# A change to a kernel

A Trainium2 kernel in raw Bass. Each change is traced through the code before it is run; then its result is given, and at the end why.

## The inputs

The reference program's inputs, by name, type and shape:

~~~text
x: float32 [16, 256, 256]
ctx_1024: float32 [16, 256, 256]
g_xattn: float32 [1]
g_ffn: float32 [1]
L0_xattn_W_kv: float32 [512, 256]
L0_xattn_b_kv: float32 [512]
L0_xattn_W_out: float32 [256, 256]
L0_xattn_b_out: float32 [256]
L0_ffn_gate_w: float32 [8, 256]
L0_ffn_w1: float32 [8, 256, 1024]
L0_ffn_w2: float32 [8, 1024, 256]
~~~

## The kernel

This version passes the check below. Parts that the changes do not touch are left out, as marked.

~~~python
from contextlib import ExitStack
import concourse.bass as bass
from concourse import mybir
def flamingo_gated_block_kernel(nc, x, ctx_in, g_xattn, g_ffn, W_kv, b_kv, W_out, b_out, gate_w, w1, w2, out):
    fp32 = mybir.dt.float32
    bf16 = mybir.dt.bfloat16
    f32r = mybir.dt.float32r
    u32 = mybir.dt.uint32
    ALU = mybir.AluOpType
    ACT = mybir.ActivationFunctionType
    AX = mybir.AxisListType
    B, T, D = x.shape
    E, _, F = w1.shape
    P = 128
    H = 16
    DK = D // H
    CAP = 2 * T // E
    G = 4
    BG = B // G
    J = T // P
    TG = BG * J
    DC = D // P
    FC = F // P
    PR = BG // 2
    HKS, HCS = (10, 11), (11, 12)
    HV, HP = max(HKS + HCS), H - min(HKS + HCS)
    EPS = 1e-5
    Q = 4
    FQ = F // Q
    NT = G * TG
    NE = G * E
    LAG = 2
    N0 = E + LAG
    R0 = BG * E
    heads = lambda t: (HKS, HCS)[t >= N0 - 1]
    assert 2 * CAP == P and TG == E and BG == 4
    x_t = x.rearrange("b (j p) c -> (b j) p c", p=P)
    c_t = ctx_in.rearrange("b (j p) c -> (b j) p c", p=P)
# ... lines 39 to 42 left out
    w1x_d = nc.dram_tensor("w1_parts", [E * Q, P, 2, DC, FQ], fp32).ap()
    xn_d = [nc.dram_tensor(f"xn_scratch{g}", [TG * P, D], fp32).ap() for g in range(G)]
    es = ExitStack()
    with es:
        def sb(name, shape, dt=fp32):
            return es.enter_context(nc.sbuf_tensor(name, shape, dt))
        def sb_overlaid(first, second):
            with nc.sbuf_tensor(*first) as one:
                pass
            return one, sb(*second)
        def sem(name):
            return es.enter_context(nc.semaphore(name))
        def sems(name, k):
            return [sem(f"{name}{i}") for i in range(k)]
        ident = sb("ident", [P, P])
# ... lines 58 to 60 left out
        tanh_g = sb("tanh_g", [P, 2])
# ... lines 62 to 64 left out
        woT = sb("woT", [P, DC, D])
        gwT = sb("gwT", [P, DC, E])
        bias_b = sb("bias_b", [3, 3 * D], bf16)
        xt = sb("xt", [P, 4, D])
        ct = sb("ct", [P, 2, D])
        ctT = sb("ctT", [P, DC, P])
        q = sb("q", [P, 2, D])
# ... lines 72 to 81 left out
        S = sb("S", [P, H * DK])
# ... lines 83 to 88 left out
        x2 = sb("x2", [P, 2, D])
        x_junk = sb("x_junk", [P, D])
        x_sum = sb("x_sum", [P, 1])
        x_mean = sb("x_mean", [P, 2])
        x_square = sb("x_square", [P, 1])
        x_shift = sb("x_shift", [P, 1])
        eps = sb("eps", [P, 1])
        st2 = sb("st2", [P, 6])
        mv2 = sb("mv2", [P, 2])
        ve = sb("ve", [P, 2])
        rs = sb("rs", [P, 2])
        xn = sb("xn", [P, 2, D])
        xnT = sb("xnT", [P, DC, P])
# ... lines 102 to 125 left out
        bank = [es.enter_context(nc.psum_tensor(f"bank{i}", [P, 512], fp32)) for i in range(8)]
        KV, S0, S1, HB, YB, XT = bank[0:2], bank[2], bank[3], bank[4:6], bank[6], bank[7]
        LB = HB + [YB, XT]
# ... lines 129 to 131 left out
        setup_t, setup_ev = sem("setup_t"), sem("setup_ev")
        bias_rows, bias_step, bias_moved = sem("bias_rows"), sem("bias_step"), sem("bias_moved")
        grec_ready, eps_ready, ve_set, shift_ready = sem("grec_ready"), sem("eps_ready"), sem("ve_set"), sem("shift_ready")
        x_loaded, c_loaded = sems("x_loaded", 4), sems("c_loaded", 2)
        ctT_psum, ctT_ready, kv_psum, kvs_ready = sem("ctT_psum"), sem("ctT_ready"), sem("kv_psum"), sem("kvs_ready")
        x_step, vex_ready, st_x2, mv_ready, ve_ready, rs_ready = (
            sem("x_step"), sem("vex_ready"), sem("st_x2"), sem("mv_ready"), sem("ve_ready"), sem("rs_ready"))
        q_ready, xn_ready = sem("q_ready"), sem("xn_ready")
# ... lines 140 to 143 left out
        coT_psum, coT_ready, wo_psum, x2_ready = sem("coT_psum"), sem("coT_ready"), sem("wo_psum"), sem("x2_ready")
        x2_stored, xn_stored = sems("x2_stored", 2), sems("xn_stored", 2)
        xnT_psum, xnT_ready, lg_psum, lg_ready = sem("xnT_psum"), sem("xnT_ready"), sem("lg_psum"), sem("lg_ready")
# ... lines 147 to 154 left out
        raw_loaded, high_made, low_psum, low_made, parts_stored = (
            sems("raw_loaded", Q), sem("high_made"), sem("low_psum"), sem("low_made"), sems("parts_stored", Q))
# ... lines 157 to 160 left out
        @block.sync
        def _(sp):
            def load_x(t):
                if t >= 4:
                    sp.wait_ge(x2_ready, t - 3)
                sp.dma_start(xt[:, t % 4, :], x_t[t]).then_inc(x_loaded[t % 4], 16)
            def load_c(t):
                if t >= 2:
                    sp.wait_ge(ctT_psum, t - 1)
                sp.dma_start(ct[:, t % 2, :], c_t[t]).then_inc(c_loaded[t % 2], 16)
            def store_x2(t):
                sp.wait_ge(x2_ready, t + 1)
                sp.dma_start(o_t[t], x2[:, t % 2, :]).then_inc(x2_stored[t % 2], 16)
            def store_xn(t):
                sp.wait_ge(xn_ready, t + 1)
                sp.dma_start(xn_d[t // TG][P * (t % TG):P * (t % TG) + P, :], xn[:, t % 2, :]).then_inc(xn_stored[t % 2], 16)
            def load_w1(n, k):
                if n > 0:
                    sp.wait_ge(h_psum, Q * (n - 1) + k + 1)
                sp.dma_start(w1in[:, k], w1x_d[Q * (n % E) + k]).then_inc(w1_loaded[k], 16)
            def load_raw(e, k):
                if e > 0:
                    sp.wait_ge(low_psum, Q * (e - 1) + k + 1)
                sp.dma_start(w1raw[:, k], w1_q[e, k]).then_inc(raw_loaded[k], 16)
            def store_parts(e, k):
                sp.wait_ge(low_made, Q * e + k + 1)
                sp.dma_start(w1x_d[Q * e + k], w1s[:, k].bitcast(fp32)).then_inc(parts_stored[k], 16)
            def load_w2(n):
                if n >= 2:
                    sp.wait_ge(y_psum, 2 * (n - 1))
                sp.dma_start(w2s[:, n % 2, :, :], w2_d[n % E]).then_inc(w2_loaded[n % 2], 16)
            sp.dma_start(con[0:1, 0:D], b_kv.rearrange("(o a n) -> o a n", o=1, a=2)[:, 0, :]).then_inc(setup_b, 16)
            sp.dma_start(co[0:1, 0:D], b_kv.rearrange("(o a n) -> o a n", o=1, a=2)[:, 1, :]).then_inc(setup_b, 16)
            sp.dma_start(bias_row[0:1, 2 * D:3 * D], b_out.rearrange("(o n) -> o n", o=1)).then_inc(setup_b, 16)
            load_c(0)
            for a in range(DC):
                sp.dma_start(wrow[:, 4 + a, :], W_out[P * a:P * (a + 1), :]).then_inc(rest_loaded, 16)
            sp.dma_start(gwrow[:, :], gate_w).then_inc(rest_loaded, 16)
            load_x(0)
            sp.dma_start(gates[:, 0:1], g_xattn.rearrange("(a n) -> a n", a=1).broadcast_to([P, 1])).then_inc(gates_loaded, 16)
            sp.dma_start(gates[:, 1:2], g_ffn.rearrange("(a n) -> a n", a=1).broadcast_to([P, 1])).then_inc(gates_loaded, 16)
            load_x(1)
            load_c(1)
            sp.wait_ge(bias_step, 5)
            for k in range(3):
                sp.dma_start(bias_b[k:k + 1, :], bias_pc[0:1, k, :]).then_inc(bias_moved, 16)
            load_c(2)
            load_x(2)
            for k in range(Q):
                load_raw(0, k)
            for e in range(2):
                load_w2(e)
            for s in range(NT + LAG + E + 1):
                n = s - N0
                if s + 3 < NT:
                    load_c(s + 3)
                if s == N0 - 1:
                    for k in range(Q):
                        sp.wait_ge(parts_stored[k], 16 * E)
                        load_w1(0, k)
                if 0 <= n and n + 1 < NE:
                    for k in range(2):
                        load_w1(n + 1, k)
                if s + 3 < NT:
                    load_x(s + 3)
                if s < E:
                    for k in range(2):
                        store_parts(s, k)
                        if s + 1 < E:
                            load_raw(s + 1, k)
                if 0 < s <= NT:
                    store_x2(s - 1)
                    store_xn(s - 1)
                if s < E:
                    for k in range(2, Q):
                        store_parts(s, k)
                        if s + 1 < E:
                            load_raw(s + 1, k)
                if 0 <= n and n + 1 < NE:
                    for k in range(2, Q):
                        load_w1(n + 1, k)
                if 1 <= n and n + 1 < NE:
                    load_w2(n + 1)
            for stored in x2_stored + xn_stored:
                sp.wait_ge(stored, 16 * NT // 2)
            for done in added:
                sp.wait_ge(done, 16 * NE)
        @block.gpsimd
        def _(pool):
            def share(heads, in0, in1, dst, n_tree, done):
                full = [P, heads, DK, DK]
                in0, in1 = in0.unsqueeze(1).broadcast_to(full), in1.unsqueeze(2).broadcast_to(full)
                pv = prod_p[:, 0:heads * DK * DK].rearrange("p (h a b) -> p h a b", a=DK, b=DK)
                pool.tensor_tensor(pv, in0, in1, ALU.mult).then_inc(prodp_s, 1)
                pool.wait_ge(prodp_s, n_tree + 1)
                src = prod_p[:, 0:heads * DK * DK].rearrange("p (r b) -> p r b", b=DK)
# ... lines 257 to 263 left out
            def rsqrt(n):
                if n < NT:
                    pool.wait_ge(vex_ready, n + 1)
                if n >= 3:
                    pool.wait_ge(ve_ready, n - 2)
                if n >= 1:
                    pool.wait_ge(q_ready, min(n, NT))
                if n >= 4:
                    pool.wait_ge(xn_ready, n - 3)
                pool.tensor_tensor(rs[:, :], ve[:, :], neg_half[:, :], ALU.pow).then_inc(rs_ready, 1)
            def scores(t):
                hk = heads(t)[0]
                qi = q[:, t % 2, :].rearrange("p (h d) -> p h d", d=DK)[:, hk:H, :]
                Kv = kvs[:, t % 2, 0:D].rearrange("p (t d) -> p t d", d=DK)
                pool.wait_ge(q_ready, t + 1)
                pool.wait_ge(kvs_ready, t + 1)
                if t > 0:
                    pool.wait_ge(Sc_ready, t)
                share(H - hk, Kv, qi, S[:, hk * DK:H * DK], 2 * t, Sp_done)
            def values(t):
                hc = heads(t)[1]
                Vv = kvs[:, t % 2, D:2 * D].rearrange("p (d t) -> p d t", t=DK)
                Ev = Ex[:, :].rearrange("p (h t) -> p h t", t=DK)[:, hc:H, :]
                pool.wait_ge(E_ready, t + 1)
                if t > 0:
                    pool.wait_ge(con_ready, t)
                share(H - hc, Vv, Ev, co[:, hc * DK:H * DK], 2 * t + 1, cop_done)
            def gather(n):
                g, e = n // E, n % E
                if e == 0:
                    pool.wait_ge(ids_ready, 2 * (g + 1))
                    for stored in xn_stored:
                        pool.wait_ge(stored, 16 * (TG // 2) * (g + 1))
                if n >= 2:
                    pool.wait_ge(xt_psum, n - 1)
                for p in range(PR):
                    pool.indirect_dma_start(out=xg[:, n % 2, p, :], out_offset=None, in_=xn_d[g][:, :],
                                            in_offset=bass.IndirectOffsetOnAxis(ap=ids[:, g % 2, p * E + e:p * E + e + 1], axis=0)
                                            ).then_inc(xg_loaded[n % 2][p], 16)
            def add_rows(n):
                g, e = n // E, n % E
                if e == 0:
                    for stored in x2_stored:
                        pool.wait_ge(stored, 16 * (TG // 2) * (g + 1))
                for p in range(PR):
                    pool.wait_ge(y_ready, 2 * n + p + 1)
# ... lines 310 to 313 left out
                                            in_=ys[:, n % 2, p, :], in_offset=None, element_offset=g * TG * P * D,
                                            compute_op=ALU.add).then_inc(added[p], 16)
            def rows_in(s):
                m = s - E
                if s >= N0 - 1 and m % E != 0 and m < NE:
                    gather(m)
            def first_rows_in(s):
                m = s - E - 1
                if s >= N0 - 1 and m % E == 0 and m < NE:
                    gather(m)
            def rows_out(s):
                if 0 <= s - N0 - 2 < NE:
                    add_rows(s - N0 - 2)
# ... lines 327 to 331 left out
            pool.wait_ge(ident_ready, 2)
            pool.tensor_scalar(minus_ident[:, :], ident[:, :], -1.0, None, ALU.mult).then_inc(minus_ready, 1)
            for beta in range(2):
                for p in range(PR):
# ... lines 336 to 342 left out
            rsqrt(1)
            for s in range(NT):
                scores(s)
                if s % TG != 1:
                    rows_in(s)
                rows_out(s)
                rsqrt(s + 2)
                first_rows_in(s)
                if s % TG == 1:
                    rows_in(s)
                values(s)
            rsqrt(NT + 2)
            for s in range(NT, N0 + NE + 2):
                first_rows_in(s)
                rows_in(s)
                rows_out(s)
        @block.vector
        def _(dve):
            def wait_apart(sem, value):
                dve.wait_ge(sem, value)
                dve.memset(spare[:, :], 0.0)
            def products(heads, in0, in1, dst, n, done):
                full = [P, heads, DK, DK]
                in0, in1 = in0.unsqueeze(1).broadcast_to(full), in1.unsqueeze(2).broadcast_to(full)
                pv = prod_v[:, 0:heads * DK * DK].rearrange("p (h a b) -> p h a b", a=DK, b=DK)
                dve.tensor_tensor(pv, in0, in1, ALU.mult).then_inc(prodv_s, 1)
                dve.wait_ge(prodv_s, n + 1)
                dve.tensor_reduce(dst, prod_v[:, 0:heads * DK * DK].rearrange("p (r b) -> p r b", b=DK), axis=AX.X, op=ALU.add).then_inc(done, 1)
            def stats(t):
                dve.wait_ge(x2_ready, t + 1)
                dve.bn_stats(st2[:, :], x2[:, t % 2, :]).then_inc(st_x2, 1)
                wait_apart(st_x2, t + 1)
                dve.bn_aggr(mv2[:, :], st2[:, :]).then_inc(mv_ready, 1)
                dve.wait_ge(mv_ready, t + 1)
                dve.tensor_scalar(ve[:, 1:2], mv2[:, 1:2], EPS, None, ALU.add).then_inc(ve_ready, 1)
            def make_xn(t):
                if t >= 2:
                    dve.wait_ge(xnT_psum, t - 1)
                    dve.wait_ge(xn_stored[t % 2], 16 * (t // 2))
                dve.wait_ge(rs_ready, t + 4)
                dve.tensor_scalar(xn[:, t % 2, :], x2[:, t % 2, :], mv2[:, 0:1], rs[:, 1:2], ALU.subtract, ALU.mult).then_inc(xn_ready, 1)
            def residual(t):
                dve.wait_ge(wo_psum, t + 1)
                if t >= 2:
                    dve.wait_ge(x2_stored[t % 2], 16 * (t // 2))
                dve.scalar_tensor_tensor(x2[:, t % 2, :], S0[:, 0:D], tanh_g[:, 0:1], xt[:, t % 4, :],
                                         ALU.mult, ALU.add).then_inc(x2_ready, 1)
            def tile(t):
                hk, hc = heads(t)
                kvp = KV[t % 2]
                row_max, row_rec = kvp[:, 0:H], kvp[:, H:2 * H]
                Kp = kvp[:, 0:D].rearrange("p (t d) -> p t d", d=DK)
                Vp = kvp[:, D:2 * D].rearrange("p (d t) -> p d t", t=DK)
                qi = q[:, t % 2, :].rearrange("p (h d) -> p h d", d=DK)[:, 0:hk, :]
                Ev = Ex[:, :].rearrange("p (h t) -> p h t", t=DK)
                dve.wait_ge(kvs_ready, t + 1)
                dve.wait_ge(q_ready, t + 1)
                products(hk, Kp, qi, S[:, 0:hk * DK], 2 * t, Sv_done)
                if t % TG == 1 and t > TG:
                    routes(t // TG - 1)
                if t > 0:
                    residual(t - 1)
                    stats(t - 1)
                dve.wait_ge(Sp_done, t + 1)
                dve.wait_ge(Sv_done, t + 1)
                Sv = S[:, :].rearrange("p (h t) -> p h t", t=DK)
                dve.reduce_max(row_max, Sv, AX.X).then_inc(mx_done, 1)
                dve.wait_ge(mx_done, t + 1)
                if t > 0:
                    dve.wait_ge(E_ready, t)
                dve.tensor_tensor(Sc[:, :].rearrange("p (h t) -> p h t", t=DK), Sv,
                                  row_max.unsqueeze(2).broadcast_to([P, H, DK]), ALU.subtract).then_inc(Sc_ready, 1)
                dve.wait_ge(E_ready, t + 1)
                dve.tensor_reduce(den[:, :], Ev, axis=AX.X, op=ALU.add).then_inc(den_done, 1)
                products(hc, Vp, Ev[:, 0:hc, :], co[:, 0:hc * DK], 2 * t + 1, cov_done)
                dve.wait_ge(den_done, t + 1)
                dve.reciprocal(row_rec, den[:, :]).then_inc(rden_done, 1)
                if t > 0:
                    make_xn(t - 1)
                if t % TG == 0 and t > 0:
                    gate_start(t // TG - 1)
                dve.wait_ge(rden_done, t + 1)
                dve.wait_ge(cop_done, t + 1)
                dve.wait_ge(cov_done, t + 1)
                if t > 0:
                    dve.wait_ge(coT_psum, t)
                dve.tensor_tensor(con[:, :].rearrange("p (h d) -> p h d", d=DK), co[:, :].rearrange("p (h d) -> p h d", d=DK),
                                  row_rec.unsqueeze(2).broadcast_to([P, H, DK]), ALU.mult).then_inc(con_ready, 1)
            v8 = lambda m: m[:, :, :, :].rearrange("p j b e -> p (j b) e")
            bc = lambda m: m[:, :].unsqueeze(2).broadcast_to([P, J * BG, E])
            def gate_start(g):
                dve.wait_ge(lg_ready, TG * (g + 1))
                dve.reduce_max(gmx[:, :], v8(lg), AX.X).then_inc(gstep, 1)
                dve.wait_ge(gstep, 3 * g + 1)
                dve.tensor_tensor(v8(lgs), v8(lg), bc(gmx), ALU.subtract).then_inc(gstep, 1)
            def gate_probs(g):
                dve.wait_ge(gexp_ready, g + 1)
                dve.reduce_sum(gsum[:, :], v8(pe_), AX.X).then_inc(gstep, 1)
                dve.wait_ge(gstep, 3 * g + 3)
                dve.reciprocal(grec[:, :], gsum[:, :]).then_inc(grec_ready, 1)
                dve.wait_ge(grec_ready, g + 1)
                dve.tensor_tensor(v8(pr), v8(pe_), bc(grec), ALU.mult).then_inc(pr_ready, 1)
# ... lines 445 to 474 left out
            def low_tokens(n):
                dve.wait_ge(xh_ready, n + 1)
                dve.tensor_tensor(xin[:, n % 2, 1].rearrange("p c n -> p (c n)"), XT[:, :],
                                  xin[:, n % 2, 0].rearrange("p c n -> p (c n)").bitcast(fp32), ALU.subtract).then_inc(xin_ready, 1)
# ... lines 479 to 509 left out
            for k in range(3):
                dve.tensor_copy(bias_pc[0:1, k, :], bias_row[0:1, :]).then_inc(bias_step, 1)
                dve.wait_ge(bias_step, 2 * k + 1)
                if k < 2:
                    dve.tensor_tensor(bias_row[0:1, :], bias_row[0:1, :], bias_pc[0:1, k, :], ALU.subtract).then_inc(bias_step, 1)
                    dve.wait_ge(bias_step, 2 * k + 2)
            dve.wait_ge(gates_tanh, 1)
            dve.wait_ge(base_ready, 1)
            for t in range(NT):
                tile(t)
                if t - N0 + 1 >= 0:
                    low_tokens(t - N0 + 1)
                if t % TG == 0 and t > 0:
                    gate_probs(t // TG - 1)
                    choose_tokens(t // TG - 1)
            residual(NT - 1)
            stats(NT - 1)
            make_xn(NT - 1)
            low_tokens(NT - N0 + 1)
            gate_start(G - 1)
            gate_probs(G - 1)
            choose_tokens(G - 1)
            routes(G - 1)
# ... lines 533 to 535 left out
        def _(act):
            def copy(dst, src, done):
                act.activation(dst, src, ACT.Copy).then_inc(done, 1)
            def take_ctT(t):
                act.wait_ge(ctT_psum, t + 1)
                copy(ctT[:, :, :].rearrange("p c t -> p (c t)"), S0[:, 0:D], ctT_ready)
            def take_kv(t):
                act.wait_ge(kv_psum, t + 1)
                if t >= 2:
                    act.wait_ge(cop_done, t - 1)
                copy(kvs[:, t % 2, :], KV[t % 2][:, :], kvs_ready)
            def exponentials(t):
                act.wait_ge(Sc_ready, t + 1)
                if t > 0:
                    act.wait_ge(cov_done, t)
                    act.wait_ge(cop_done, t)
                act.activation(Ex[:, :], Sc[:, :], ACT.Exp, scale=DK ** -0.5).then_inc(E_ready, 1)
            def take_coT(t):
                act.wait_ge(coT_psum, t + 1)
                copy(coT[:, :, :].rearrange("p c t -> p (c t)"), S1[:, 0:D], coT_ready)
            def x_stats(t):
                act.wait_ge(x_loaded[t % 4], 16 * (t // 4) + 16)
                act.activation(x_junk[:, :], xt[:, t % 4, :], ACT.Copy, accum_out=x_sum[:, :]).then_inc(x_step, 1)
                act.wait_ge(x_step, 3 * t + 1)
                act.activation(x_mean[:, t % 2:t % 2 + 1], x_sum[:, :], ACT.Copy, scale=-1.0 / D).then_inc(x_step, 1)
                act.wait_ge(x_step, 3 * t + 2)
                act.activation(x_junk[:, :], xt[:, t % 4, :], ACT.Square, bias=x_mean[:, t % 2:t % 2 + 1],
                               accum_out=x_square[:, :]).then_inc(x_step, 1)
                act.wait_ge(x_step, 3 * t + 3)
                if t > 0:
                    act.wait_ge(rs_ready, t)
                act.activation(ve[:, 0:1], x_square[:, :], ACT.Identity, bias=eps[:, :], scale=1.0 / D).then_inc(vex_ready, 1)
            def make_q(t):
                act.wait_ge(rs_ready, t + 1)
                act.activation(x_shift[:, :], x_mean[:, t % 2:t % 2 + 1], ACT.Copy, scale=rs[:, 0:1]).then_inc(shift_ready, 1)
                act.wait_ge(shift_ready, t + 1)
                if t >= 2:
                    act.wait_ge(Sv_done, t - 1)
                    act.wait_ge(Sp_done, t - 1)
                act.activation(q[:, t % 2, :], xt[:, t % 4, :], ACT.Identity, bias=x_shift[:, :], scale=rs[:, 0:1]).then_inc(q_ready, 1)
            def take_xnT(t):
                act.wait_ge(xnT_psum, t + 1)
                copy(xnT[:, :, :].rearrange("p c t -> p (c t)"), S1[:, 0:D], xnT_ready)
            def take_logits(t):
                act.wait_ge(lg_psum, t + 1)
                i = t % TG
                copy(lg[:, i % J, i // J, :], S1[:, D:D + E], lg_ready)
            def gate_exp(g):
                act.wait_ge(gstep, 3 * g + 2)
                act.activation(pe_[:, :, :, :].rearrange("p j b e -> p (j b e)"),
                               lgs[:, :, :, :].rearrange("p j b e -> p (j b e)"), ACT.Exp).then_inc(gexp_ready, 1)
            def take_xh(n):
                act.wait_ge(xt_psum, n + 1)
                copy(xin[:, n % 2, 0].rearrange("p c n -> p (c n)"), XT[:, :], xh_ready)
            def gelu(n, k):
                act.wait_ge(h_psum, Q * n + k + 1)
                act.activation(hT[:, n % 2, 2 * k:2 * k + 2, :].rearrange("p f n -> p (f n)"), HB[k % 2][:, :], ACT.Gelu).then_inc(h_ready, 1)
            def take_y(n):
                g, e = n // E, n % E
                act.wait_ge(y_psum, 2 * n + 2)
                if e == 0:
                    act.wait_ge(gts_ready, 2 * (g + 1))
                for p in range(PR):
                    if n >= 2:
                        act.wait_ge(added[p], 16 * (n - 1))
                    act.activation(ys[:, n % 2, p, :], YB[:, D * p:D * (p + 1)], ACT.Copy,
                                   scale=gts[:, g % 2, p * E + e:p * E + e + 1]).then_inc(y_ready, 1)
# ... lines 603 to 607 left out
            def take_low(e, k):
                act.wait_ge(low_psum, Q * e + k + 1)
                copy(w1s[:, k, 1], LB[k][:, :].rearrange("p (c f) -> p c f", c=DC), low_made)
            def split_w1(e, ks):
                for k in ks:
                    make_high(e, k)
                for k in ks:
                    take_low(e, k)
# ... lines 616 to 620 left out
            for c in range(DC):
# ... lines 622 to 624 left out
                act.activation(wkvT[:, c, D:2 * D].rearrange("p (d t) -> p t d", t=H),
                               src[:, D:2 * D].rearrange("p (t d) -> p t d", d=DK), ACT.Copy).then_inc(setup_ev, 1)
            for c in range(DC):
                act.wait_ge(setup_t, DC + c + 1)
                src = bank[5 + 2 * c]
                act.activation(woT[:, c, :], src[:, 0:D], ACT.Copy)
                act.activation(gwT[:, c, :], src[:, D:D + E], ACT.Copy).then_inc(setup_ev, 1)
            act.wait_ge(gates_loaded, 2 * 16)
            act.activation(tanh_g[:, :], gates[:, :], ACT.Tanh).then_inc(gates_tanh, 1)
            take_kv(0)
            take_ctT(1)
            act.wait_ge(eps_ready, 1)
            act.wait_ge(ve_set, 1)
            for t in range(2):
                x_stats(t)
                make_q(t)
            for s in range(N0 + NE + 1):
                n = s - N0
                if 0 < s <= NT:
                    take_coT(s - 1)
                if s + 1 < NT:
                    take_kv(s + 1)
                if 0 <= n < NE:
                    gelu(n, 0)
                    gelu(n, 1)
                if s + 2 < NT:
                    x_stats(s + 2)
                if s < E:
                    split_w1(s, (0, 1))
                if s < NT:
                    exponentials(s)
                if 0 <= n < NE:
                    gelu(n, 2)
                    gelu(n, 3)
                if 0 < s <= NT:
                    take_xnT(s - 1)
                if 0 <= n + 1 < NE:
                    take_xh(n + 1)
                if s + 2 < NT:
                    take_ctT(s + 2)
                if 0 < s <= NT:
                    take_logits(s - 1)
                if s < E:
                    split_w1(s, (2, 3))
                if s % TG == 0 and 0 < s <= NT:
                    gate_exp(s // TG - 1)
                if s + 2 < NT:
                    make_q(s + 2)
                if 0 <= n - 1 < NE:
                    take_y(n - 1)
        @block.tensor
        def _(pe):
            def transposes(dst, src, n):
                for c in range(n):
                    ins = pe.transpose(dst[:, P * c:P * (c + 1)], src[:, P * c:P * (c + 1)], ident[:, :])
                return ins
            def ctx_transposes(t):
                pe.wait_ge(c_loaded[t % 2], 16 * (t // 2) + 16)
                transposes(S0, ct[:, t % 2, :], DC).then_inc(ctT_psum, 1)
            def project_kv(t):
                pe.wait_ge(ctT_ready, t + 1)
                if t >= 2:
                    pe.wait_ge(cov_done, t - 1)
                for c in range(DC):
                    pe.matmul(KV[t % 2][:, :], ctT[:, c, :], wkvT[:, c, :], start=(c == 0), stop=False)
                if t == 0:
                    pe.wait_ge(bias_moved, 3 * 16)
                pe.matmul(KV[t % 2][:, :], ones_b[:, :], bias_b[:, 0:2 * D], start=False, stop=True).then_inc(kv_psum, 1)
            def co_transposes(t):
                pe.wait_ge(con_ready, t + 1)
                if t > 0:
                    pe.wait_ge(lg_ready, t)
                transposes(S1, con[:, :], DC).then_inc(coT_psum, 1)
            def project_out(t):
                pe.wait_ge(coT_ready, t + 1)
                for c in range(DC):
                    pe.matmul(S0[:, 0:D], coT[:, c, :], woT[:, c, :], start=(c == 0), stop=False)
                pe.matmul(S0[:, 0:D], ones_b[:, :], bias_b[:, 2 * D:3 * D], start=False, stop=True).then_inc(wo_psum, 1)
            def xn_transposes(t):
                pe.wait_ge(xn_ready, t + 1)
                transposes(S1, xn[:, t % 2, :], DC).then_inc(xnT_psum, 1)
            def logits(t):
                pe.wait_ge(xnT_ready, t + 1)
                for c in range(DC):
                    ins = pe.matmul(S1[:, D:D + E], xnT[:, c, :], gwT[:, c, :], start=(c == 0), stop=(c == DC - 1))
                ins.then_inc(lg_psum, 1)
# ... lines 711 to 716 left out
            def route_columns(g):
                pe.wait_ge(lists_ready, 2 * (g + 1))
                for v in range(2):
                    ins = pe.matmul(XT[:, T + R0 * v:T + R0 * (v + 1)], lists2[:, v].rearrange("r b s -> r (b s)"),
                                    ident[0:R0, 0:R0], start=True, stop=True)
                ins.then_inc(route_psum, 1)
            def token_transposes(n):
                if n >= 1:
                    pe.wait_ge(xin_ready, n)
                if n % E == 0:
                    pe.wait_ge(gts_ready, 2 * (n // E + 1))
                for p in range(PR):
                    pe.wait_ge(xg_loaded[n % 2][p], 16 * (n // 2 + 1))
                    for c in range(DC):
                        ins = pe.transpose(XT[:, D * c + P * p:D * c + P * (p + 1)], xg[:, n % 2, p, P * c:P * (c + 1)], ident[:, :])
                ins.then_inc(xt_psum, 1)
            def hidden(n, k):
                pe.wait_ge(w1_loaded[k], 16 * (n + 1))
                if k == 0:
                    pe.wait_ge(xin_ready, n + 1)
                if 4 * n + k >= 2:
                    pe.wait_ge(h_ready, 4 * n + k - 1)
                terms = [(c, w, x_) for c in range(DC) for w, x_ in ((0, 0), (0, 1), (1, 0))]
                for f in range(2):
                    for m, (c, w, x_) in enumerate(terms):
                        ins = pe.matmul(HB[k % 2][:, D * f:D * (f + 1)], w1in[:, k, w, c, P * f:P * (f + 1)].bitcast(f32r),
                                        xin[:, n % 2, x_, c, :], start=(m == 0), stop=(m == len(terms) - 1))
                ins.then_inc(h_psum, 1)
# ... lines 745 to 767 left out
            def low_part(e, k):
                pe.wait_ge(high_made, Q * e + k + 1)
                if e > 0:
                    pe.wait_ge(low_made, Q * (e - 1) + k + 1)
                pe.matmul(LB[k][:, :], ident[:, :], w1raw[:, k].rearrange("p c f -> p (c f)"), start=True, stop=False)
                pe.matmul(LB[k][:, :], minus_ident[:, :], w1s[:, k, 0].rearrange("p c f -> p (c f)"),
                          start=False, stop=True).then_inc(low_psum, 1)
# ... lines 775 to 786 left out
                pe.transpose(bank[5 + 2 * c][:, D:D + E], gwrow[:, cols], ident[0:E, 0:E]).then_inc(setup_t, 1)
            pe.wait_ge(setup_ev, DC)
            project_kv(0)
            ctx_transposes(1)
            pe.wait_ge(setup_ev, 2 * DC)
            pe.wait_ge(minus_ready, 1)
            for s in range(N0 + NE + 1):
                n = s - N0
                if 0 < s <= NT:
                    co_transposes(s - 1)
                if s + 1 < NT:
                    project_kv(s + 1)
                if s == N0 - 1:
                    pe.wait_ge(low_made, Q * E)
                if 0 < s <= NT:
                    project_out(s - 1)
                if s % TG == 1 and TG < s <= NT + 1:
                    prob_transposes(s // TG - 1)
                if 0 <= n < NE:
                    hidden(n, 0)
                    hidden(n, 1)
                if 0 <= n - 1 < NE:
                    outputs(n - 1, 0)
                if s < E:
                    for k in range(2):
                        low_part(s, k)
                if 0 <= n < NE:
                    hidden(n, 2)
                    hidden(n, 3)
                if s % TG == 1 and TG < s <= NT + 1:
                    route_columns(s // TG - 1)
                if 0 < s <= NT:
                    xn_transposes(s - 1)
                if 0 <= n + 1 < NE:
                    token_transposes(n + 1)
                if s + 2 < NT:
                    ctx_transposes(s + 2)
                if 0 < s <= NT:
                    logits(s - 1)
                if s < E:
                    for k in range(2, Q):
                        low_part(s, k)
                if 0 <= n - 1 < NE:
                    outputs(n - 1, 1)
_INS = ['x', 'ctx_1024', 'g_xattn', 'g_ffn', 'L0_xattn_W_kv', 'L0_xattn_b_kv', 'L0_xattn_W_out', 'L0_xattn_b_out',
        'L0_ffn_gate_w', 'L0_ffn_w1', 'L0_ffn_w2']
_OUTS = [((16, 256, 256), 'float32')]
def kernel(**inputs):
# ... lines 835 to 840 left out
    for name in _INS:
        a = _np.ascontiguousarray(inputs[name])
        arrays[f"in_{name}_dram"] = a
        args.append(nc.dram_tensor(f"in_{name}_dram", a.shape, _mybir.dt.from_np(a.dtype), kind="ExternalInput").ap())
    for i, (shape, dtype) in enumerate(_OUTS):
        dt = _mybir.dt.from_np(_np.dtype(dtype))
        args.append(nc.dram_tensor(f"out_{i}_dram", shape, dt, kind="ExternalOutput").ap())
# ... lines 848 to 852 left out
~~~

## The check

Each version is built for the chip and then run in the instruction-level simulator with its race detector on. The run must end, and the outputs must be finite and agree with the reference within bounds. A version can fail by a data race, a semaphore race, a deadlock, NaN or inf, wrong values, a read of memory that it has not written, or a refusal by the build. The simulator fills memory that was never written with NaN and refuses most reads of bytes that still belong to an earlier tile.

## Change 1, to the kernel above

~~~diff
--- before.py
+++ after.py
@@ -22,17 +22,19 @@
     DC = D // P
     FC = F // P
     PR = BG // 2
-    HKS, HCS = (10, 11), (11, 12)
-    HV, HP = max(HKS + HCS), H - min(HKS + HCS)
+    EARLY, LATE, ROUTING = (10, 11), (11, 12), (9, 10)
+    HV, HP = max(LATE), H - min(ROUTING)
     EPS = 1e-5
     Q = 4
     FQ = F // Q
     NT = G * TG
     NE = G * E
-    LAG = 2
+    LAG = 3
+    XB = 6
     N0 = E + LAG
     R0 = BG * E
-    heads = lambda t: (HKS, HCS)[t >= N0 - 1]
+    routing = lambda s: s % TG == 2 and s > TG
+    heads = lambda t: ROUTING if routing(t) else LATE if t >= N0 - 1 else EARLY
     assert 2 * CAP == P and TG == E and BG == 4
     x_t = x.rearrange("b (j p) c -> (b j) p c", p=P)
     c_t = ctx_in.rearrange("b (j p) c -> (b j) p c", p=P)
@@ -65,7 +67,7 @@
         woT = sb("woT", [P, DC, D])
         gwT = sb("gwT", [P, DC, E])
         bias_b = sb("bias_b", [3, 3 * D], bf16)
-        xt = sb("xt", [P, 4, D])
+        xt = sb("xt", [P, XB, D])
         ct = sb("ct", [P, 2, D])
         ctT = sb("ctT", [P, DC, P])
         q = sb("q", [P, 2, D])
@@ -95,6 +97,8 @@
         eps = sb("eps", [P, 1])
         st2 = sb("st2", [P, 6])
         mv2 = sb("mv2", [P, 2])
+        x2_mean = sb("x2_mean", [P, 2])
+        x2_shift = sb("x2_shift", [P, 1])
         ve = sb("ve", [P, 2])
         rs = sb("rs", [P, 2])
         xn = sb("xn", [P, 2, D])
@@ -132,7 +136,8 @@
         setup_t, setup_ev = sem("setup_t"), sem("setup_ev")
         bias_rows, bias_step, bias_moved = sem("bias_rows"), sem("bias_step"), sem("bias_moved")
         grec_ready, eps_ready, ve_set, shift_ready = sem("grec_ready"), sem("eps_ready"), sem("ve_set"), sem("shift_ready")
-        x_loaded, c_loaded = sems("x_loaded", 4), sems("c_loaded", 2)
+        shift2_ready, mean2_ready = sem("shift2_ready"), sem("mean2_ready")
+        x_loaded, c_loaded = sems("x_loaded", XB), sems("c_loaded", 2)
         ctT_psum, ctT_ready, kv_psum, kvs_ready = sem("ctT_psum"), sem("ctT_ready"), sem("kv_psum"), sem("kvs_ready")
         x_step, vex_ready, st_x2, mv_ready, ve_ready, rs_ready = (
             sem("x_step"), sem("vex_ready"), sem("st_x2"), sem("mv_ready"), sem("ve_ready"), sem("rs_ready"))
@@ -161,9 +166,9 @@
         @block.sync
         def _(sp):
             def load_x(t):
-                if t >= 4:
-                    sp.wait_ge(x2_ready, t - 3)
-                sp.dma_start(xt[:, t % 4, :], x_t[t]).then_inc(x_loaded[t % 4], 16)
+                if t >= XB:
+                    sp.wait_ge(x2_ready, t - XB + 1)
+                sp.dma_start(xt[:, t % XB, :], x_t[t]).then_inc(x_loaded[t % XB], 16)
             def load_c(t):
                 if t >= 2:
                     sp.wait_ge(ctT_psum, t - 1)
@@ -204,16 +209,16 @@
             sp.wait_ge(bias_step, 5)
             for k in range(3):
                 sp.dma_start(bias_b[k:k + 1, :], bias_pc[0:1, k, :]).then_inc(bias_moved, 16)
-            load_c(2)
             load_x(2)
+            load_x(3)
             for k in range(Q):
                 load_raw(0, k)
             for e in range(2):
                 load_w2(e)
-            for s in range(NT + LAG + E + 1):
+            for s in range(N0 + NE + 1):
                 n = s - N0
-                if s + 3 < NT:
-                    load_c(s + 3)
+                if s + 2 < NT:
+                    load_c(s + 2)
                 if s == N0 - 1:
                     for k in range(Q):
                         sp.wait_ge(parts_stored[k], 16 * E)
@@ -221,16 +226,15 @@
                 if 0 <= n and n + 1 < NE:
                     for k in range(2):
                         load_w1(n + 1, k)
-                if s + 3 < NT:
-                    load_x(s + 3)
+                if s + 4 < NT:
+                    load_x(s + 4)
                 if s < E:
                     for k in range(2):
                         store_parts(s, k)
                         if s + 1 < E:
                             load_raw(s + 1, k)
-                if 0 < s <= NT:
-                    store_x2(s - 1)
-                    store_xn(s - 1)
+                if 2 <= s <= NT + 1:
+                    store_xn(s - 2)
                 if s < E:
                     for k in range(2, Q):
                         store_parts(s, k)
@@ -239,6 +243,8 @@
                 if 0 <= n and n + 1 < NE:
                     for k in range(2, Q):
                         load_w1(n + 1, k)
+                if 0 < s <= NT:
+                    store_x2(s - 1)
                 if 1 <= n and n + 1 < NE:
                     load_w2(n + 1)
             for stored in x2_stored + xn_stored:
@@ -264,12 +270,12 @@
             def rsqrt(n):
                 if n < NT:
                     pool.wait_ge(vex_ready, n + 1)
-                if n >= 3:
-                    pool.wait_ge(ve_ready, n - 2)
+                if n >= 4:
+                    pool.wait_ge(ve_ready, n - 3)
                 if n >= 1:
                     pool.wait_ge(q_ready, min(n, NT))
-                if n >= 4:
-                    pool.wait_ge(xn_ready, n - 3)
+                if n >= 5:
+                    pool.wait_ge(xn_ready, n - 4)
                 pool.tensor_tensor(rs[:, :], ve[:, :], neg_half[:, :], ALU.pow).then_inc(rs_ready, 1)
             def scores(t):
                 hk = heads(t)[0]
@@ -314,12 +320,12 @@
                                             in_=ys[:, n % 2, p, :], in_offset=None, element_offset=g * TG * P * D,
                                             compute_op=ALU.add).then_inc(added[p], 16)
             def rows_in(s):
-                m = s - E
-                if s >= N0 - 1 and m % E != 0 and m < NE:
+                m = s - E - 2
+                if m >= 0 and m % E != 0 and m < NE:
                     gather(m)
             def first_rows_in(s):
-                m = s - E - 1
-                if s >= N0 - 1 and m % E == 0 and m < NE:
+                m = s - E - 2
+                if m >= 0 and m % E == 0 and m < NE:
                     gather(m)
             def rows_out(s):
                 if 0 <= s - N0 - 2 < NE:
@@ -343,19 +349,17 @@
             rsqrt(1)
             for s in range(NT):
                 scores(s)
-                if s % TG != 1:
-                    rows_in(s)
-                rows_out(s)
                 rsqrt(s + 2)
-                first_rows_in(s)
-                if s % TG == 1:
-                    rows_in(s)
-                values(s)
-            rsqrt(NT + 2)
-            for s in range(NT, N0 + NE + 2):
-                first_rows_in(s)
                 rows_in(s)
                 rows_out(s)
+                first_rows_in(s)
+                values(s)
+            for s in range(NT, N0 + NE + 2):
+                if s < NT + 2:
+                    rsqrt(s + 2)
+                rows_in(s)
+                rows_out(s)
+                first_rows_in(s)
         @block.vector
         def _(dve):
             def wait_apart(sem, value):
@@ -374,18 +378,15 @@
                 wait_apart(st_x2, t + 1)
                 dve.bn_aggr(mv2[:, :], st2[:, :]).then_inc(mv_ready, 1)
                 dve.wait_ge(mv_ready, t + 1)
+                if t >= 1:
+                    dve.wait_ge(rs_ready, t + 4)
                 dve.tensor_scalar(ve[:, 1:2], mv2[:, 1:2], EPS, None, ALU.add).then_inc(ve_ready, 1)
-            def make_xn(t):
-                if t >= 2:
-                    dve.wait_ge(xnT_psum, t - 1)
-                    dve.wait_ge(xn_stored[t % 2], 16 * (t // 2))
-                dve.wait_ge(rs_ready, t + 4)
-                dve.tensor_scalar(xn[:, t % 2, :], x2[:, t % 2, :], mv2[:, 0:1], rs[:, 1:2], ALU.subtract, ALU.mult).then_inc(xn_ready, 1)
+                dve.tensor_scalar(x2_mean[:, t % 2:t % 2 + 1], mv2[:, 0:1], -1.0, None, ALU.mult).then_inc(mean2_ready, 1)
             def residual(t):
                 dve.wait_ge(wo_psum, t + 1)
                 if t >= 2:
                     dve.wait_ge(x2_stored[t % 2], 16 * (t // 2))
-                dve.scalar_tensor_tensor(x2[:, t % 2, :], S0[:, 0:D], tanh_g[:, 0:1], xt[:, t % 4, :],
+                dve.scalar_tensor_tensor(x2[:, t % 2, :], S0[:, 0:D], tanh_g[:, 0:1], xt[:, t % XB, :],
                                          ALU.mult, ALU.add).then_inc(x2_ready, 1)
             def tile(t):
                 hk, hc = heads(t)
@@ -398,11 +399,8 @@
                 dve.wait_ge(kvs_ready, t + 1)
                 dve.wait_ge(q_ready, t + 1)
                 products(hk, Kp, qi, S[:, 0:hk * DK], 2 * t, Sv_done)
-                if t % TG == 1 and t > TG:
+                if routing(t):
                     routes(t // TG - 1)
-                if t > 0:
-                    residual(t - 1)
-                    stats(t - 1)
                 dve.wait_ge(Sp_done, t + 1)
                 dve.wait_ge(Sv_done, t + 1)
                 Sv = S[:, :].rearrange("p (h t) -> p h t", t=DK)
@@ -412,15 +410,21 @@
                     dve.wait_ge(E_ready, t)
                 dve.tensor_tensor(Sc[:, :].rearrange("p (h t) -> p h t", t=DK), Sv,
                                   row_max.unsqueeze(2).broadcast_to([P, H, DK]), ALU.subtract).then_inc(Sc_ready, 1)
+                if t > 0 and not routing(t):
+                    residual(t - 1)
                 dve.wait_ge(E_ready, t + 1)
                 dve.tensor_reduce(den[:, :], Ev, axis=AX.X, op=ALU.add).then_inc(den_done, 1)
                 products(hc, Vp, Ev[:, 0:hc, :], co[:, 0:hc * DK], 2 * t + 1, cov_done)
+                if t > 0 and routing(t):
+                    residual(t - 1)
+                if t > 0:
+                    stats(t - 1)
+                if 0 <= t - N0 + 1:
+                    low_tokens(t - N0 + 1)
+                if routing(t + 1):
+                    gate_start(t // TG - 1)
                 dve.wait_ge(den_done, t + 1)
                 dve.reciprocal(row_rec, den[:, :]).then_inc(rden_done, 1)
-                if t > 0:
-                    make_xn(t - 1)
-                if t % TG == 0 and t > 0:
-                    gate_start(t // TG - 1)
                 dve.wait_ge(rden_done, t + 1)
                 dve.wait_ge(cop_done, t + 1)
                 dve.wait_ge(cov_done, t + 1)
@@ -517,15 +521,13 @@
             dve.wait_ge(base_ready, 1)
             for t in range(NT):
                 tile(t)
-                if t - N0 + 1 >= 0:
-                    low_tokens(t - N0 + 1)
-                if t % TG == 0 and t > 0:
+                if routing(t + 1):
                     gate_probs(t // TG - 1)
                     choose_tokens(t // TG - 1)
             residual(NT - 1)
             stats(NT - 1)
-            make_xn(NT - 1)
             low_tokens(NT - N0 + 1)
+            low_tokens(NT - N0 + 2)
             gate_start(G - 1)
             gate_probs(G - 1)
             choose_tokens(G - 1)
@@ -554,12 +556,12 @@
                 act.wait_ge(coT_psum, t + 1)
                 copy(coT[:, :, :].rearrange("p c t -> p (c t)"), S1[:, 0:D], coT_ready)
             def x_stats(t):
-                act.wait_ge(x_loaded[t % 4], 16 * (t // 4) + 16)
-                act.activation(x_junk[:, :], xt[:, t % 4, :], ACT.Copy, accum_out=x_sum[:, :]).then_inc(x_step, 1)
+                act.wait_ge(x_loaded[t % XB], 16 * (t // XB) + 16)
+                act.activation(x_junk[:, :], xt[:, t % XB, :], ACT.Copy, accum_out=x_sum[:, :]).then_inc(x_step, 1)
                 act.wait_ge(x_step, 3 * t + 1)
                 act.activation(x_mean[:, t % 2:t % 2 + 1], x_sum[:, :], ACT.Copy, scale=-1.0 / D).then_inc(x_step, 1)
                 act.wait_ge(x_step, 3 * t + 2)
-                act.activation(x_junk[:, :], xt[:, t % 4, :], ACT.Square, bias=x_mean[:, t % 2:t % 2 + 1],
+                act.activation(x_junk[:, :], xt[:, t % XB, :], ACT.Square, bias=x_mean[:, t % 2:t % 2 + 1],
                                accum_out=x_square[:, :]).then_inc(x_step, 1)
                 act.wait_ge(x_step, 3 * t + 3)
                 if t > 0:
@@ -572,7 +574,16 @@
                 if t >= 2:
                     act.wait_ge(Sv_done, t - 1)
                     act.wait_ge(Sp_done, t - 1)
-                act.activation(q[:, t % 2, :], xt[:, t % 4, :], ACT.Identity, bias=x_shift[:, :], scale=rs[:, 0:1]).then_inc(q_ready, 1)
+                act.activation(q[:, t % 2, :], xt[:, t % XB, :], ACT.Identity, bias=x_shift[:, :], scale=rs[:, 0:1]).then_inc(q_ready, 1)
+            def make_xn(t):
+                act.wait_ge(rs_ready, t + 5)
+                act.wait_ge(mean2_ready, t + 1)
+                act.activation(x2_shift[:, :], x2_mean[:, t % 2:t % 2 + 1], ACT.Copy, scale=rs[:, 1:2]).then_inc(shift2_ready, 1)
+                act.wait_ge(shift2_ready, t + 1)
+                if t >= 2:
+                    act.wait_ge(xnT_psum, t - 1)
+                    act.wait_ge(xn_stored[t % 2], 16 * (t // 2))
+                act.activation(xn[:, t % 2, :], x2[:, t % 2, :], ACT.Identity, bias=x2_shift[:, :], scale=rs[:, 1:2]).then_inc(xn_ready, 1)
             def take_xnT(t):
                 act.wait_ge(xnT_psum, t + 1)
                 copy(xnT[:, :, :].rearrange("p c t -> p (c t)"), S1[:, 0:D], xnT_ready)
@@ -632,45 +643,52 @@
             act.wait_ge(gates_loaded, 2 * 16)
             act.activation(tanh_g[:, :], gates[:, :], ACT.Tanh).then_inc(gates_tanh, 1)
             take_kv(0)
-            take_ctT(1)
             act.wait_ge(eps_ready, 1)
             act.wait_ge(ve_set, 1)
             for t in range(2):
                 x_stats(t)
                 make_q(t)
+            x_stats(2)
             for s in range(N0 + NE + 1):
                 n = s - N0
+                if s + 1 < NT:
+                    take_ctT(s + 1)
+                if 0 <= n < NE:
+                    gelu(n, 0)
+                    gelu(n, 1)
+                if s < E:
+                    split_w1(s, (0, 1))
                 if 0 < s <= NT:
                     take_coT(s - 1)
                 if s + 1 < NT:
                     take_kv(s + 1)
-                if 0 <= n < NE:
-                    gelu(n, 0)
-                    gelu(n, 1)
-                if s + 2 < NT:
-                    x_stats(s + 2)
-                if s < E:
-                    split_w1(s, (0, 1))
-                if s < NT:
+                if 0 <= n + 1 < NE and not routing(s):
+                    take_xh(n + 1)
+                if s < NT and not routing(s):
                     exponentials(s)
+                if 2 <= s <= NT + 1:
+                    make_xn(s - 2)
                 if 0 <= n < NE:
                     gelu(n, 2)
                     gelu(n, 3)
-                if 0 < s <= NT:
-                    take_xnT(s - 1)
-                if 0 <= n + 1 < NE:
-                    take_xh(n + 1)
-                if s + 2 < NT:
-                    take_ctT(s + 2)
-                if 0 < s <= NT:
-                    take_logits(s - 1)
                 if s < E:
                     split_w1(s, (2, 3))
-                if s % TG == 0 and 0 < s <= NT:
-                    gate_exp(s // TG - 1)
+                if routing(s) and 0 <= n - 1 < NE:
+                    take_y(n - 1)
+                if 2 <= s <= NT + 1:
+                    take_xnT(s - 2)
+                    take_logits(s - 2)
+                if s + 3 < NT:
+                    x_stats(s + 3)
                 if s + 2 < NT:
                     make_q(s + 2)
-                if 0 <= n - 1 < NE:
+                if routing(s + 1) and s <= NT + 1:
+                    gate_exp(s // TG - 1)
+                if s < NT and routing(s):
+                    exponentials(s)
+                if 0 <= n + 1 < NE and routing(s):
+                    take_xh(n + 1)
+                if 0 <= n - 1 < NE and not routing(s):
                     take_y(n - 1)
         @block.tensor
         def _(pe):
@@ -680,6 +698,8 @@
                 return ins
             def ctx_transposes(t):
                 pe.wait_ge(c_loaded[t % 2], 16 * (t // 2) + 16)
+                if t >= 3:
+                    pe.wait_ge(x2_ready, t - 2)
                 transposes(S0, ct[:, t % 2, :], DC).then_inc(ctT_psum, 1)
             def project_kv(t):
                 pe.wait_ge(ctT_ready, t + 1)
@@ -787,46 +807,48 @@
                 pe.transpose(bank[5 + 2 * c][:, D:D + E], gwrow[:, cols], ident[0:E, 0:E]).then_inc(setup_t, 1)
             pe.wait_ge(setup_ev, DC)
             project_kv(0)
-            ctx_transposes(1)
             pe.wait_ge(setup_ev, 2 * DC)
             pe.wait_ge(minus_ready, 1)
             for s in range(N0 + NE + 1):
                 n = s - N0
+                if s + 1 < NT:
+                    ctx_transposes(s + 1)
+                if 0 <= n < NE:
+                    hidden(n, 0)
+                    hidden(n, 1)
+                if s < E:
+                    for k in range(2):
+                        low_part(s, k)
                 if 0 < s <= NT:
                     co_transposes(s - 1)
                 if s + 1 < NT:
                     project_kv(s + 1)
-                if s == N0 - 1:
-                    pe.wait_ge(low_made, Q * E)
                 if 0 < s <= NT:
                     project_out(s - 1)
-                if s % TG == 1 and TG < s <= NT + 1:
+                if routing(s) and s <= NT + 2:
+                    if s // TG == 1:
+                        pe.wait_ge(low_made, Q * E)
                     prob_transposes(s // TG - 1)
-                if 0 <= n < NE:
-                    hidden(n, 0)
-                    hidden(n, 1)
+                elif 0 <= n + 1 < NE:
+                    token_transposes(n + 1)
                 if 0 <= n - 1 < NE:
                     outputs(n - 1, 0)
-                if s < E:
-                    for k in range(2):
-                        low_part(s, k)
                 if 0 <= n < NE:
                     hidden(n, 2)
                     hidden(n, 3)
-                if s % TG == 1 and TG < s <= NT + 1:
-                    route_columns(s // TG - 1)
-                if 0 < s <= NT:
-                    xn_transposes(s - 1)
-                if 0 <= n + 1 < NE:
-                    token_transposes(n + 1)
-                if s + 2 < NT:
-                    ctx_transposes(s + 2)
-                if 0 < s <= NT:
-                    logits(s - 1)
                 if s < E:
                     for k in range(2, Q):
                         low_part(s, k)
-                if 0 <= n - 1 < NE:
+                if routing(s) and s <= NT + 2:
+                    if 0 <= n - 1 < NE:
+                        outputs(n - 1, 1)
+                    route_columns(s // TG - 1)
+                if 2 <= s <= NT + 1:
+                    xn_transposes(s - 2)
+                    logits(s - 2)
+                if routing(s) and s <= NT + 2:
+                    token_transposes(n + 1)
+                elif 0 <= n - 1 < NE:
                     outputs(n - 1, 1)
 _INS = ['x', 'ctx_1024', 'g_xattn', 'g_ffn', 'L0_xattn_W_kv', 'L0_xattn_b_kv', 'L0_xattn_W_out', 'L0_xattn_b_out',
         'L0_ffn_gate_w', 'L0_ffn_w1', 'L0_ffn_w2']
~~~

### Trace

1. The hunks, in diff order.
 - Constants: head splits, `LAG` 2→3 (N0 = 11), `XB` = 6, `routing`.
 - `xt` grows to 6 slots with `x_loaded`. New `x2_mean`, `x2_shift`, `shift2_ready` and `mean2_ready`.
 - SP: `load_x` uses XB, loads are reordered, `store_xn(s - 2)`, and `store_x2` comes later.
 - Pool: `rsqrt` waits are loosened by one; `rows_in` and `first_rows_in` are reindexed; the loop order changes.
 - DVE: `make_xn` is removed; `stats` gains a wait and writes `x2_mean`; `residual`, `stats`, `low_tokens` and `gate_start` move.
 - ACT: `make_xn` is added; the loop is reordered, with `take_xnT(s - 2)` and `take_logits(s - 2)`.
 - PE: `ctx_transposes` gains an `x2_ready` wait; the loop is reordered, with `xn_transposes(s - 2)` and `logits(s - 2)`.

2. Sizes: D = 256 and T = 256 give J = 2, TG = 8, E = 8, NT = 32, NE = 32. `routing` holds at s = 10, 18, 26, 34. `LATE` peaks at 12 and `ROUTING` bottoms at 9, so HV = 12 and HP = 7. The widest Pool share is 16 - 9 = 7 and the widest DVE share is 12, so both product buffers fit their names. The extra SBUF for `xt` is 2 KiB per partition, and for `x2_mean` and `x2_shift` a few words.

3. The `xt` ring. `load_x(t)` for t >= 6 waits `x2_ready >= t - 5`, which is residual(t - 6), the last reader of slot t % 6. `make_q(t - 6)` precedes that residual through the attention chain. `x_stats(t)` waits 16 * (t // 6) + 16, one DMA per slot turn. This closes.

4. Does ACT's `make_xn` read everything after it is written? It waits `mean2_ready >= t + 1`, so the `x2_mean` write of stats(t) has completed, and that follows x2(t) on DVE. It waits `rs_ready >= t + 5`, which is rsqrt(t + 4), and that waits `ve_ready >= t + 1`. `x2_shift` is rewritten only after rsqrt(t + 5), which waits `xn_ready >= t + 1`. The bias and scale operands are `[P, 1]` SBUF columns, legal for ScalarE.

5. Can residual(t + 2) overwrite `x2[:, t % 2]` while `make_xn(t)` still reads it? PE's `xn_transposes(t)` at s = t + 2 waits `xn_ready >= t + 1`. project_out(t + 2) comes later on PE, and residual waits for its `wo_psum`. The overwrite is ordered.

6. S0 sharing. At s, ctx_transposes(s + 1) waits `x2_ready >= s - 1`, which is residual(s - 2), the reader of project_out(s - 2). project_out(s - 1) follows project_kv(s + 1), which waits `ctT_ready >= s + 2`. The bank's users are ordered.

7. `ve` column 1. stats(t) waits `rs_ready >= t + 4` only for t >= 1. At t = 0, in tile(1), DVE writes `ve[:, 1:2]` with no `rs_ready` wait. rsqrt(3), issued by Pool at s = 1 after scores(1), reads `ve[:, :]`, and its `ve_ready` wait begins only at n = 4. Could another chain order the two? DVE has by then waited `Sp_done >= 2` (before rsqrt(3) on Pool), `E_ready >= 2` and `wo_psum >= 1`. exponentials(1) comes before ACT's first `rs_ready >= 4` wait, which is in x_stats(4). `cop_done >= 2` is waited only after stats(0). No printed line orders them. The column rsqrt(3) produces is not used, so values do not suffer, but it is an unordered pair.

8. S1 on PE, first trips. `co_transposes(t)` is untouched by the diff: `if t > 0: pe.wait_ge(lg_ready, t)`. `lg_ready` is incremented once per `take_logits`, so the value t needs logits 0 to t - 1 computed and taken. Before the change, logits(s - 1) ran at trip s, so co_transposes(s - 1) needed logits(s - 2) from trip s - 1.
 - After, s = 1: co_transposes(0) has no `lg_ready` wait. No logits are issued, because of `if 2 <= s <= NT + 1`.
 - s = 2: PE issues ctx_transposes(3), then low_part(2, 0) and low_part(2, 1), then co_transposes(1), which waits `lg_ready >= 1`.
 - `lg_ready` reaches 1 only by take_logits(0), which waits `lg_psum >= 1`, raised by logits(0).
 - logits(0) is issued by `logits(s - 2)` at s = 2, below co_transposes(1) in the same PE program.

9. Can anything release that wait? The sequence is PE's own program, and the wait stands in front of the matmuls that would satisfy it. The Trainium skill's page on the tensor engine says its matmuls start and complete in program order, with only weight loads pulled ahead, so logits(0) cannot pass co_transposes(1). On ACT at s = 2, take_coT(1) waits `coT_psum >= 2`, which co_transposes(1) would raise, so ACT also stops before take_logits(0). The printed setup and loop show no other increment of `lg_ready`. The cycle is closed.

10. Do earlier waits let the run get that far? At s = 0 ACT needs rsqrt(2) for x_stats(3). Pool issues that after scores(0), with `vex_ready >= 3` from the x_stats(2) before the loop and `q_ready >= 2` from make_q(1). At s = 2, ctx_transposes(3) needs `x2_ready >= 1`, residual(0) in tile(1), which needs project_out(0) of PE trip 1. PE therefore reaches co_transposes(1) and stops.

11. Remaining places, briefly. `gate_start(t // TG - 1)` at t = 9 waits `lg_ready >= 8`, which would need take_logits(7) of trip 9; the stop at trip 2 comes long before. Bodies of `prob_transposes`, `routes`, `choose_tokens`, `add_rows`, `outputs`, `make_high` and `split_experts` are partly left out and do not bear on the cycle.

12. Weighing. Two faults stand. The unordered `ve` pair at tile 1 comes from a missing first-trip wait and may be reported by the race detector. The stop at PE trip 2 is certain on every schedule: `logits` moved one trip later while the `lg_ready` count in `co_transposes` stayed. The certain fault ranks first, so the forecast is a run that hangs, with PE on `lg_ready`, ACT on `coT_psum`, and the other engines behind them; the `ve` race is the second candidate.

Verdict before the run: it deadlocks (chance of passing: 2 in 100).

### Result

The version failed with a data race.

~~~text
RaceCondition: Single-core race (core 0)
WRITE(ve) without proper synchronization with prior op READ(ve) which is Pool instruction #34, but this WRITE is only synchronized with Pool instructions through #33.
Prior Instruction I-821 :  PL TensorTensor wait:S[q_ready]>=3 out=[dt.float32@rs_set:[[2, 128], [1, 2]]] in=[dt.float32@ve_set:[[2, 128], [1, 2]], dt.float32@neg_half_set:[[2, 128], [1, 2]]] op=AluOpType.pow  update:S[rs_ready]++1
Current Instruction I-2304 : DVE TensorScalarPtr wait:S[mv_ready]>=1 out=[dt.float32@ve_set+1:[[2, 128], [1, 1]]] in=[dt.float32@mv2_set+1:[[2, 128], [1, 1]], 0.00001] op0=AluOpType.add reverse0=False op1=AluOpType.bypass reverse1=False apply_transpose=False is_tensor_scalar_addr=False is_scalar_tensor_tensor=False is_tensor_tensor_scan=False negate_second_output=False  update:S[ve_ready]++1
~~~

## Trying a fix

Step 7 found it: I-821, Pool #34 waiting `q_ready` >= 3, is rsqrt(3), and I-2304, with `mv_ready` >= 1, is the `ve` write of stats(0). The `t >= 1` guard drops `rs_ready` >= 4. Step 8's cycle in `co_transposes` is still ahead and is mended too.

~~~diff
--- before.py
+++ after.py
@@ -379,6 +379,5 @@
                 dve.bn_aggr(mv2[:, :], st2[:, :]).then_inc(mv_ready, 1)
                 dve.wait_ge(mv_ready, t + 1)
-                if t >= 1:
-                    dve.wait_ge(rs_ready, t + 4)
+                dve.wait_ge(rs_ready, t + 4)
                 dve.tensor_scalar(ve[:, 1:2], mv2[:, 1:2], EPS, None, ALU.add).then_inc(ve_ready, 1)
                 dve.tensor_scalar(x2_mean[:, t % 2:t % 2 + 1], mv2[:, 0:1], -1.0, None, ALU.mult).then_inc(mean2_ready, 1)
@@ -713,6 +712,6 @@
             def co_transposes(t):
                 pe.wait_ge(con_ready, t + 1)
-                if t > 0:
-                    pe.wait_ge(lg_ready, t)
+                if t > 1:
+                    pe.wait_ge(lg_ready, t - 1)
                 transposes(S1, con[:, :], DC).then_inc(coT_psum, 1)
             def project_out(t):
~~~

`rs_ready` >= 4 puts the first write after rsqrt(3), which needs only x_stats(3), make_q(2) and scores(1), so no cycle arises. `co_transposes(t)` now waits for take_logits(t - 2), issued one trip earlier, the last S1 reader before it. The remaining risk is left-out code: the tail of the DVE program may count low_tokens from N0, and `prob_transposes` and `outputs` carry unseen waits. Chance of passing: 71 in 100.

The patched version passed the check.

The run confirms that the two hunks together pass the check; neither was tested alone, and the patched version was not run on a chip. For the check, the patch cures the unordered `ve` pair. It gives up one overlap: the `ve` write of stats(0) now waits for rsqrt(3). The forecast's remark on the DVE tail was a guess at left-out lines; no printed line shows another place to mend.

## Why change 1 failed

The rule behind the message is that an engine's write must be synchronised after another engine's prior read of the same bytes, whether or not the value is used. Before the change rsqrt(3) waited `ve_ready >= 1`, so it read after stats(0). `rs[:, 1:2]` is read only by make_xn, first after rsqrt(4).

The second rule: an in-order engine's wait must not need an increment that depends on an instruction later in that engine's own program. Before, logits(t - 1) stood a trip ahead of co_transposes(t).

On a chip. Only the checker objects to this; by the code and the pages no harm to the result on a chip follows (not run).

The trace in hindsight. Step 7 found the pair and its missing wait; step 12 misplaced it: "The certain fault ranks first, so the forecast is a run that hangs". It never asked whether the race is reached before the stop. PE blocks at co_transposes(1) of trip 2, and stats(0) in tile(1) needs nothing from there: `wo_psum >= 1` comes from trip 1 and `E_ready >= 2` from exponentials(1) on ACT's trip 1. So DVE issues the write before PE can reach the `lg_ready` wait: co_transposes(1) first waits `con_ready >= 2`, which DVE raises at the end of tile(1), after stats(0). Step 12 also called the race something that "may be reported", though step 7 had found no order between the two, which is enough for the detector. Two slips did not affect the forecast: step 2's list of `routing` trips leaves out s = 42, which the ACT and PE loops reach, and step 11 names `split_experts`, which no printed line has.

The second fault, the `lg_ready` cycle of steps 8 to 10, holds in the code, but the failing run was stopped by the race report before it could show. In the patched version `pe.wait_ge(lg_ready, t - 1)` under `if t > 1:` lets co_transposes(1) go on, and on `lg_ready` co_transposes(2) needs only logits(0) taken, issued one trip before; that run ended and passed.

To carry over. When a semaphore wait is loosened by one trip, as in rsqrt, recheck the first trip of the opposite wait, since a guard such as `if t >= 1:` may skip the case that is now unordered. When two faults stand, list which instructions still run before the stop.
